# A change to a kernel

A Trainium2 kernel in raw Bass. Each change is traced through the code before it is run; then its result is given, and at the end why.

## The inputs

From the reference program:

~~~python
kernel_name = 'mk_prb_d2_jaxref_r8_1ff470'
~~~

The reference program's inputs, by name, type and shape:

~~~text
L0_attn_x: float32 [32, 256, 128]
L0_attn_Wq: float32 [128, 128]
L0_attn_bq: float32 [128]
L0_attn_Wk: float32 [128, 128]
L0_attn_bk: float32 [128]
L0_attn_Wv: float32 [128, 128]
L0_attn_bv: float32 [128]
L0_attn_Wo: float32 [128, 128]
L0_attn_bo: float32 [128]
L0_attn_g: float32 [16]
L0_attn_Wg1: float32 [64, 128]
L0_attn_bg1: float32 [64]
L0_attn_Wg2: float32 [16, 64]
L0_attn_bg2: float32 [16]
L0_ffn_Wr1: float32 [128, 32]
L0_ffn_br1: float32 [32]
L0_ffn_Wr2: float32 [32, 8]
L0_ffn_br2: float32 [8]
L0_ffn_Ws1: float32 [128, 512]
L0_ffn_bs1: float32 [512]
L0_ffn_Ws2: float32 [512, 128]
L0_ffn_bs2: float32 [128]
L0_ffn_We1: float32 [8, 128, 512]
L0_ffn_be1: float32 [8, 512]
L0_ffn_We2: float32 [8, 512, 128]
L0_ffn_be2: float32 [8, 128]
L1_attn_A_re: float32 [128, 64]
L1_attn_A_im: float32 [128, 64]
L1_attn_log_dt: float32 [128]
L1_attn_C_re: float32 [128, 64]
L1_attn_C_im: float32 [128, 64]
L1_attn_D: float32 [128]
L1_attn_W_out: float32 [128, 256]
L1_attn_b_out: float32 [256]
L1_attn_gamma: float32 [128]
L1_attn_beta: float32 [128]
L1_ffn_attn_nw: float32 [128]
L1_ffn_attn_nb: float32 [128]
L1_ffn_wg: float32 [128, 8]
L1_ffn_inter_w: float32 [8, 128, 512]
L1_ffn_inter_b: float32 [8, 512]
L1_ffn_output_w: float32 [8, 512, 128]
L1_ffn_output_b: float32 [8, 128]
L1_ffn_res_inter_w: float32 [128, 512]
L1_ffn_res_inter_b: float32 [512]
L1_ffn_res_output_w: float32 [512, 128]
L1_ffn_res_output_b: float32 [128]
L1_ffn_res_coef: float32 [128, 2]
~~~

## The kernel

This version passes the check below. Parts that the changes do not touch are left out, as marked.

~~~python
from contextlib import ExitStack, contextmanager
import numpy as np
import concourse.bass as bass
from concourse import mybir
F32 = mybir.dt.float32
F16 = mybir.dt.float16
ALU = mybir.AluOpType
ACT = mybir.ActivationFunctionType
AX = mybir.AxisListType
P = 128
B, T, D = 32, 256, 128
TOKENS = B * T
TILES = TOKENS // P
H, DK = 16, 8
# ... lines 15 to 23 left out
GROUPS = TILES // GROUP
# ... lines 25 to 27 left out
PAIRS = H // 2
# ... lines 29 to 57 left out
    def __init__(self, engine, sem, first=0):
        self.engine, self.sem, self.first, self.n = engine, sem, first, 0
# ... lines 60 to 74 left out
def wait_from(engine, sem, value):
    if isinstance(value, int) and value <= 0:
        return
    engine.wait_ge(sem, value)
def staggered(engine, steps, count=GROUPS, buffers=2):
    peeled = 4
    for i in range(peeled):
        for step, lag in steps:
            if i >= lag:
                step(i - lag, (i - lag) % buffers)
    with engine.Fori(0, (count - peeled) // buffers) as r:
        for u in range(buffers):
            for step, lag in steps:
                step(r * buffers + (u + peeled - lag), (u - lag) % buffers)
    for i in range(count, count + max(lag for _, lag in steps)):
        for step, lag in steps:
            if i - lag < count:
                step(i - lag, (i - lag) % buffers)
# ... lines 93 to 96 left out
        ps = ctx.enter_context(nc.psum_tensor("ps", [P, 8, 512], F32))
# ... lines 98 to 154 left out
    ps, cst, ident = m["ps"], m["cst"], m["ident"]
# ... lines 156 to 173 left out
        sem, block = ctx.enter_context(stage(nc, "k_",
            ("loaded", "dt", "args", "expo", "sine", "pair", "turned", "copied", "product", "taps",
                "zeroed", "cleaned", "blank", "numbered", "chain")))
# ... lines 177 to 320 left out
def norm_and_router(nc, a, m):
    ps, stream, xT, ident = m["ps"], m["stream"], m["xT"], m["ident"]
    with ExitStack() as ctx:
# ... lines 324 to 334 left out
        sem, block = ctx.enter_context(stage(nc, "n_",
            ("loaded", "ones", "kept", "xn_ready", "turned", "xT_ready", "hidden_ready", "relu_ready", "gelu_done",
                "logits_ready", "logits_copied", "stats", "moments", "raised", "rstd")))
# ... lines 338 to 346 left out
        def _(pool):
            def root(g, u):
                inverse_root(pool, sem, g, rstd[:, u], m["power"])
            def keep(g, u):
# ... lines 351 to 353 left out
            staggered(pool, [(root, 0), (keep, 1)])
        @block.vector
        def _(dve):
            dve.memset(hidden[R1:R1 + 1, :, :], 1.0).then_inc(sem["ones"], 1)
            def measure(g, u):
                moments(dve, sem, g, stream, g * GROUP, stats[:, u], mv[:, u], rstd[:, u], m["post"], EPS)
            def normalise(g, u):
# ... lines 361 to 367 left out
            def take_logits(g, u):
# ... lines 369 to 373 left out
            staggered(dve, [(measure, 0), (normalise, 1), (take_logits, 4)])
        @block.tensor
        def _(pe):
# ... lines 377 to 398 left out
            staggered(pe, [(turn, 0), (make_hidden, 1), (make_logits, 2)])
        @block.scalar
        def _(act):
# ... lines 402 to 415 left out
            staggered(act, [(take_xT, 0), (activate, 1)])
# ... lines 417 to 432 left out
    ps, cst, weights = m["ps"], m["cst"], m["weights"]
# ... lines 434 to 444 left out
        before = sb("before2", [P, E, TILES])
        lots = sb("lots", [P, 4, E])
        reached = sb("reached", [P, LOTS[0], E])
        sem, block = ctx.enter_context(stage(nc, "t_",
            ("loaded", "args", "expo", "gate", "gated", "mask", "counts", "chain")))
# ... lines 450 to 473 left out
            tt, ts = dve.tensor_tensor, dve.tensor_scalar
            dve.wait_ge(sem["gated"], 1)
            c.did(ts(m["gate"][:, :], m["gate"][:, :], gs[:, :], None, ALU.mult))
            softmax_parts(c, dve, (sem["expo"], 1), sem["args"], weights[:, :, 0:E], v[0], z, v[1])
            c.did(dve.memset(ones[:, :], 1.0))
            first_of(c, dve, mask1, z, v[0], v[4], jrev)
            c.did(ts(m["rowbuf"][:, :, ROW_E1], v[4][:, :], -1.0, float(E), ALU.mult, ALU.add))
            c.link(dve.scalar_tensor_tensor(z[:, :, :], mask1[:, :, :], -2.0, z[:, :, :], ALU.mult, ALU.add))
            first_of(c, dve, mask2, z, v[1], v[4], jrev)
            tt(chosen[:, :, :], mask1[:, :, :], mask2[:, :, :], ALU.add).then_inc(sem["mask"], 1)
            tt(v[2][:, :], v[1][:, :], v[0][:, :], ALU.subtract).then_inc(sem["args"], 1)
            dve.wait_ge(sem["expo"], 2)
            c.link(ts(v[3][:, :], v[2][:, :], 1.0, None, ALU.add))
            c.link(dve.reciprocal(v[3][:, :], v[3][:, :]))
            c.link(tt(v[2][:, :], v[2][:, :], v[3][:, :], ALU.mult))
            c.did(tt(m["rowbuf"][:, :, ROW_DW], v[3][:, :], v[2][:, :], ALU.subtract))
            c.did(dve.tensor_copy(m["rowbuf"][:, :, ROW_W2], v[2][:, :]))
            token = cst[:, C_TOKEN:C_TOKEN + TILES]
            c.did(ts(m["rowbuf"][:, :, ROW_ID], token, float(TOKENS), None, ALU.add))
            dve.wait_ge(sem["counts"], 1)
            places(c, dve, ps, ones, before, place, lots[:, 0, :])
            size, end, start, tmp = (lots[:, k, :] for k in range(4))
            c.link(ts(tmp, size, 1.0 / LOT, 0.5 - 0.5 / LOT, ALU.mult, ALU.add))
            c.link(ts(tmp, tmp, 1.5 * 2.0 ** 23, None, ALU.add))
            c.link(ts(tmp, tmp, -1.5 * 2.0 ** 23, None, ALU.add))
            c.link(dve.tensor_tensor_scan(end, ones[:, 0:E], tmp, 0.0, ALU.mult, ALU.add))
            c.link(tt(start, end, tmp, ALU.subtract))
            c.link(dve.scalar_tensor_tensor(place[:, :, :], start.unsqueeze(1).broadcast_to([P, TILES, E]),
                                            float(LOT), place[:, :, :], ALU.mult, ALU.add))
            for choice, mask in enumerate((mask1, mask2)):
                c.link(tt(z[:, :, :], mask[:, :, :], place[:, :, :], ALU.mult))
                c.link(dve.tensor_reduce(v[4][:, :], z[:, :, :], AX.X, ALU.add))
                c.link(dve.tensor_copy(m["slots"][:, choice, :], v[4][:, :]))
            n = LOTS[0]
            c.link(tt(reached[:, :, :], cst[:, C_COUNT:C_COUNT + n].unsqueeze(2).broadcast_to([P, n, E]),
                      end.unsqueeze(1).broadcast_to([P, n, E]), ALU.is_ge))
            c.link(dve.tensor_reduce(m["table"][:, :], reached[:, :, :], AX.X, ALU.add))
            c.link(ts(m["table"][:, :], m["table"][:, :], float(E - 1), None, ALU.min))
            c.did(dve.tensor_copy(m["table_int"][:, :], m["table"][:, :]))
def attention(nc, a, m):
    ps, stream, xT, ident, ident16 = m["ps"], m["stream"], m["xT"], m["ident"], m["ident16"]
    with ExitStack() as ctx:
        def sb(name, shape, dt=F32):
            return ctx.enter_context(nc.sbuf_tensor(name, shape, dt))
        wqkv = sb("wqkv", [P, 3 * D])
        wo = sb("wo", [D, D])
        xs = sb("xs", [P, 2, T])
        qk = sb("qk", [P, 2, 2 * D])
        sq = sb("sq", [P, 2, 2 * D])
        rn, guess, root = sb("rn", [P, 4 * H]), sb("guess", [P, 4 * H]), sb("root", [P, 4 * H])
        stack = [sb("q_stack", [P, 2 * H, 4, DK], F16), sb("k_stack", [P, 2 * H, 4, DK], F16)]
        stackT = [sb("q_stackT", [P, 2, 4, T], F16), sb("k_stackT", [P, 2, 4, T], F16)]
        vext = sb("vext", [P, 2, 2, H, VW])
        probs = sb("probs", [P, 2, 2, 2, T])
        oT = sb("oT", [P, 4, T])
        rsum = sb("rsum", [P, 2, H])
        on = sb("on", [P, 2, D])
        onT = sb("onT", [P, T])
        sem, block = ctx.enter_context(stage(nc, "a_",
            ("loaded", "v_zero", "v_ready", "xs_ready", "projected", "qkv_ready", "squared", "summed", "norms", "highs", "normal", "turned",
                "stacked", "rsum", "stackT_ready", "scores", "probs", "pv", "oT_ready", "out_turned", "on_ready",
                "on_turned", "onT_ready", "mixed", "added", "scattered")))
        xb = ps[:, 4:6, :]
        def take_stack(copy, which, par):
            copy(stackT[which][:, par, :, :], xb[:, which, :].bitcast(F16).rearrange("p (g t) -> p g t", t=T))\
                .then_inc(sem["stackT_ready"], 1)
        def over_batches(engine, body):
            body(0, 0)
            with engine.Fori(0, B // 2 - 2) as i:
                body(i * 2 + 1, 1)
                body(i * 2 + 2, 0)
            for b in range(B - 3, B):
                body(b, b % 2)
        def lacks(b, n):
            return isinstance(b, int) and not 0 <= b + n < B
        @block.sync
        def _(sp):
            sp.dma_start(wqkv[:, :], a["wqkv"]).then_inc(sem["loaded"], 16)
            sp.dma_start(wo[:, :], a["wo"]).then_inc(sem["loaded"], 16)
            sp.dma_start(m["packs"][:, :, :], a["experts0"][:, 0:E, :]).then_inc(m["packs_loaded"], 16)
        @block.tensor
        def _(pe):
            def project(b, par):
                pe.wait_ge(sem["xs_ready"], b + 1)
                for t in range(2):
                    ins = pe.matmul(xb[:, t, 0:3 * D], xs[:, par, P * t:P * t + P], wqkv[:, :], start=True, stop=True)
                ins.then_inc(sem["projected"], 1)
            def turn_stacks(b):
                pe.wait_ge(sem["stacked"], b + 1)
                wait_from(pe, sem["added"], b - 1)
                for which in range(2):
                    bank = xb[:, which, :].bitcast(F16)
                    for g in range(4):
                        for t in range(2):
                            ins = pe.transpose(bank[:, g * T + t * P:g * T + t * P + P],
                                               stack[which][:, t * H + 4 * g:t * H + 4 * g + 4, :, :]
                                               .rearrange("p h s d -> p (h s d)"), ident16[:, :])
                ins.then_inc(sem["turned"], 1)
            def score(b, par, p):
                if p == 0:
                    pe.wait_ge(sem["stackT_ready"], 2 * b + 2)
                wait_from(pe, sem["probs"], b * PAIRS + p - 1)
                for kt in range(2):
                    for j in range(2):
                        g, r = divmod(2 * p + j, 4)
                        rows = slice(32 * r, 32 * r + 32)
                        ins = pe.matmul(ps[:, 2 * (p % 2) + j, kt * T:kt * T + T],
                                        stackT[1][rows, par, g, kt * P:kt * P + P],
                                        stackT[0][rows, par, g, :], start=True, stop=True,
                                        tile_position=(32 * r, 0))
                ins.then_inc(sem["scores"], 1)
            def weigh(b, par, p):
                pe.wait_ge(sem["probs"], b * PAIRS + p + 1)
                if p % 4 == 0:
                    wait_from(pe, sem["oT_ready"], 2 * b - 1 + p // 4)
                for kt in range(2):
                    for j in range(2):
                        g, r = divmod(2 * p + j, 4)
                        ins = pe.matmul(ps[32 * r:32 * r + 32, 6 + g // 2, (g % 2) * T:(g % 2) * T + T],
                                        vext[:, par, kt, 2 * p + j, :], probs[:, p % 2, j, kt, :],
                                        start=(kt == 0), stop=(kt == 1), tile_position=(0, 32 * r),
                                        skip_group_check=True)
                ins.then_inc(sem["pv"], 1)
            def turn_out(b):
                pe.wait_ge(sem["oT_ready"], 2 * b + 2)
                if not lacks(b, 2):
                    pe.wait_ge(sem["qkv_ready"], b + 3)
                elif lacks(b, 1):
                    pe.wait_ge(sem["added"], B - 1)
                for t in range(2):
                    for g in range(4):
                        ins = pe.transpose(xb[:, t, P * g:P * g + P], oT[:, g, P * t:P * t + P], ident)
                ins.then_inc(sem["out_turned"], 1)
            def turn_normal(b):
                pe.wait_ge(sem["on_ready"], b + 1)
                for t in range(2):
                    ins = pe.transpose(xb[:, 0, P * t:P * t + P], on[:, t, :], ident)
                ins.then_inc(sem["on_turned"], 1)
            def mix(b):
                pe.wait_ge(sem["onT_ready"], b + 1)
                for t in range(2):
                    ins = pe.matmul(xb[:, 1, P * t:P * t + P], onT[:, P * t:P * t + P], wo[:, :],
                                    start=True, stop=True)
                ins.then_inc(sem["mixed"], 1)
            def body(b, par):
# ... lines 619 to 637 stand in the diff
            turn_stacks(0)
            score(0, 0, 0)
            project(1, 1)
            over_batches(pe, body)
            turn_out(B - 1)
            turn_normal(B - 1)
            mix(B - 1)
        @block.scalar
        def _(act):
            def slice_x(b, par):
                wait_from(act, sem["projected"], b - 1)
                act.copy(xs[:, par, :], xT[:, bass.ds(b * T, T)]).then_inc(sem["xs_ready"], 1)
            def take_k(b, par):
                act.wait_ge(sem["turned"], b + 1)
                take_stack(act.copy, 1, par)
            def body(b, par):
# ... lines 654 to 666 stand in the diff
            over_batches(act, body)
        @block.gpsimd
        def _(pool):
            def scatter(b):
                for t in range(2):
                    for choice in range(2):
                        scatter_tile(pool, m, 0, 2 * b + t, choice).then_inc(sem["scattered"], 16)
            for b in range(B):
                scatter(b)
            pool.wait_ge(sem["scattered"], 16 * 2 * TILES)
        @block.vector
        def _(dve):
            def take_qkv(b, par):
                dve.wait_ge(sem["projected"], b + 1)
                wait_from(dve, sem["pv"], (b - 1) * PAIRS)
                rows = m["rows"]
                wide = rows[:, R_BQKV:R_BQKV + 2 * D].unsqueeze(1).broadcast_to([P, 2, 2 * D])
                dve.tensor_tensor(qk[:, :, :], xb[:, :, 0:2 * D], wide, ALU.add)
                for t in range(2):
                    ins = dve.tensor_tensor(
                        vext[:, par, t, :, 0:DK],
                        xb[:, t, 2 * D:3 * D].rearrange("p (h d) -> p h d", d=DK),
                        rows[:, R_BQKV + 2 * D:R_BQKV + 3 * D].rearrange("p (h d) -> p h d", d=DK), ALU.add)
                ins.then_inc(sem["qkv_ready"], 1)
            def norms(b):
                dve.wait_ge(sem["qkv_ready"], b + 1)
                dve.tensor_tensor(sq[:, :, :], qk[:, :, :], qk[:, :, :], ALU.mult).then_inc(sem["squared"], 1)
                dve.wait_ge(sem["squared"], b + 1)
                dve.tensor_reduce(rn[:, :], sq[:, :, :].rearrange("p t (h d) -> p (t h) d", d=DK),
                                  AX.X, ALU.add).then_inc(sem["summed"], 1)
            def roots(b):
                dve.wait_ge(sem["summed"], b + 1)
                inverse_roots(Chain(dve, sem["norms"], b * ROOT_STEPS), rn, guess, root)
            def unit(b):
                dve.tensor_tensor(sq[:, :, :].rearrange("p t (h d) -> p (t h) d", d=DK),
                                  qk[:, :, :].rearrange("p t (h d) -> p (t h) d", d=DK),
                                  root[:, :].unsqueeze(2).broadcast_to([P, 4 * H, DK]),
                                  ALU.mult).then_inc(sem["normal"], 1)
            def split(b):
                dve.wait_ge(sem["normal"], b + 1)
                wait_from(dve, sem["turned"], b)
                highs = []
                for which, high in ((0, slice(0, 4, 2)), (1, slice(0, 4, 3))):
                    x3 = sq[:, :, :].rearrange("p t (w h d) -> p t w h d", w=2, d=DK)[:, :, which, :, :]
                    for t in range(2):
                        wide = x3[:, t].unsqueeze(2).broadcast_to([P, H, 2, DK])
                        highs.append((which, high, t, wide))
                for which, high, t, wide in highs:
                    ins = dve.tensor_copy(stack[which][:, t * H:t * H + H, high, :], wide)
                ins.then_inc(sem["highs"], 1)
                dve.wait_ge(sem["highs"], b + 1)
                for which, high, t, wide in highs:
                    low = slice(1, 4, 2) if which == 0 else slice(1, 3)
                    s = stack[which][:, t * H:t * H + H, :, :]
                    ins = dve.tensor_tensor(s[:, :, low, :], wide,
                                            s[:, :, 0:1, :].broadcast_to([P, H, 2, DK]), ALU.subtract)
                ins.then_inc(sem["stacked"], 1)
            def take_stacks(b, par):
                dve.wait_ge(sem["turned"], b + 1)
                take_stack(dve.tensor_copy, 0, par)
            def take_out(b, half):
                dve.wait_ge(sem["pv"], b * PAIRS + 4 * half + 4)
                wait_from(dve, sem["out_turned"], b)
                dve.tensor_copy(oT[:, 2 * half:2 * half + 2, :], ps[:, 6 + half, :].rearrange(
                    "p (g t) -> p g t", t=T)).then_inc(sem["oT_ready"], 1)
            def normalise(b):
                dve.wait_ge(sem["out_turned"], b + 1)
                o = xb[:, :, :].rearrange("p t (h e) -> p t h e", e=VW)
                dve.reciprocal(rsum[:, :, :], o[:, :, :, DK]).then_inc(sem["rsum"], 1)
                dve.wait_ge(sem["rsum"], b + 1)
                for t in range(2):
                    ins = dve.tensor_tensor(on[:, t, :].rearrange("p (h d) -> p h d", d=DK), o[:, t, :, 0:DK],
                                            rsum[:, t, :].unsqueeze(2).broadcast_to([P, H, DK]), ALU.mult)
                ins.then_inc(sem["on_ready"], 1)
            def gate(b):
                dve.wait_ge(sem["on_turned"], b + 1)
                dve.tensor_scalar(onT[:, :], xb[:, 0, 0:T], m["gate"][:, bass.ds(b, 1)], None, ALU.mult)\
                   .then_inc(sem["onT_ready"], 1)
            def add(b):
                dve.wait_ge(sem["mixed"], b + 1)
# ... lines 747 to 749 left out
            def body(b, par):
                if not lacks(b, 1):
                    take_qkv(b + 1, 1 - par)
                    norms(b + 1)
                if not lacks(b, -1):
                    normalise(b - 1)
                if not lacks(b, 1):
                    roots(b + 1)
                if not lacks(b, -1):
                    gate(b - 1)
                if not lacks(b, 1):
                    unit(b + 1)
                    split(b + 1)
                if not lacks(b, -1):
                    add(b - 1)
                take_out(b, 0)
                if not lacks(b, 1):
                    take_stacks(b + 1, 1 - par)
# ... lines 768 to 779 left out
            normalise(B - 1)
# ... lines 781 to 786 left out
    pe.matmul(m["ps"][:, 2, :], ones[:, :], flat, start=True, stop=True).then_inc(sem["counts"], 1)
# ... lines 788 to 800 left out
def grouped(nc, a, m, layer):
    ps, ident = m["ps"], m["ident"]
# ... lines 803 to 805 left out
    with ExitStack() as ctx:
# ... lines 807 to 818 left out
        sem, block = ctx.enter_context(stage(nc, f"r{layer}_",
            ["loaded", "own_ready", "turned", "x_ready", "upped", "hidden_ready", "downed",
                "first_ready", "picked", "weight_ready", "biased", "y_ready", "y_seen", "y_free"]
               + [f"rows{j}" for j in range(UNROLL)] + [f"sent{j}" for j in range(UNROLL)]))
# ... lines 823 to 835 left out
        def _(dve):
# ... lines 837 to 877 left out
            staggered(dve, [(get_own, 0), (take_x, 0), (put_y, 2)], lots, UNROLL)
        @block.gpsimd
        def _(pool):
# ... lines 881 to 892 left out
            staggered(pool, [(free, 2), (send, 0)], lots, UNROLL)
        @block.tensor
        def _(pe):
# ... lines 896 to 921 left out
            staggered(pe, [(turn, 0), (make_hidden, 1), (make_out, 2)], lots, UNROLL)
        @block.scalar
        def _(act):
# ... lines 925 to 934 left out
            staggered(act, [(activate, 0)], lots, UNROLL)
def shared(nc, a, m, layer):
    ps, stream, xT, weights, ident = m["ps"], m["stream"], m["xT"], m["weights"], m["ident"]
    act_func = (ACT.Silu, ACT.Gelu_apprx_tanh)[layer]
    choices = 2 - layer
    with ExitStack() as ctx:
# ... lines 941 to 948 left out
        sem, block = ctx.enter_context(stage(nc, f"e{layer}_",
            ("loaded", "upped", "hidden_ready", "downed", "bias_ready", "summed",
                "added", "chain", "routed0", "routed1", "stats", "moments", "raised", "rstd", "added_seen", "scattered")))
        y = m["y_dram"][layer][0:choices * TOKENS, :].rearrange("(c t p) d -> c p t d", c=choices, p=P)
        @block.sync
        def _(sp):
# ... lines 955 to 962 left out
            if layer == 0:
                staggered(sp, [(load_routed, 0)])
        @block.gpsimd
        def _(pool):
            def root(g, u):
                inverse_root(pool, sem, g, rstd[:, u], m["power"])
            if layer == 0:
                staggered(pool, [(root, 0)])
# ... lines 971 to 1011 left out
        def _(dve):
# ... lines 1013 to 1043 left out
            def measure(g, u):
# ... lines 1045 to 1047 left out
            def normalise(g, u):
# ... lines 1049 to 1052 left out
            staggered(dve, [(add_all, 0)] if layer else [(normalise, 2), (measure, 1), (add_all, 0)])
def add_routed(nc, m, out):
    stream = m["stream"]
    buffers = 4
    with ExitStack() as ctx:
        routed = ctx.enter_context(nc.sbuf_tensor("routed1", [P, buffers, GROUP, D], F32))
        sem, block = ctx.enter_context(stage(nc, "z_", ["added", "stored"] + [f"routed{u}" for u in range(buffers)]))
        y = m["y_dram"][1][0:TOKENS, :].rearrange("(t p) d -> p t d", p=P)
        @block.sync
        def _(sp):
# ... lines 1063 to 1065 left out
            staggered(sp, [(load, 0)], GROUPS, buffers)
        @block.vector
        def _(dve):
# ... lines 1069 to 1072 left out
            staggered(dve, [(add, 0)], GROUPS, buffers)
        @block.scalar
        def _(act):
# ... lines 1076 to 1079 left out
            staggered(act, [(store, 0)], GROUPS, buffers)
# ... lines 1081 to 1109 left out
    ps, xn, ident = m["ps"], m["xn"], m["ident"]
# ... lines 1111 to 1116 left out
        sem, block = ctx.enter_context(stage(nc, "c_",
            ("loaded0", "loaded1", "xc_ready", "convolved", "yb_ready", "turned", "placed")))
# ... lines 1119 to 1182 left out
def glu_and_norm(nc, a, m):
    ps, stream, ident, rows = m["ps"], m["stream"], m["ident"], m["rows"]
    y = m["xT"][:, :].rearrange("p (t h) -> p t h", h=D)
    with ExitStack() as ctx:
# ... lines 1187 to 1194 left out
        sem, block = ctx.enter_context(stage(nc, "g_",
            ("loaded", "staged", "turned", "yT_ready", "projected", "biased", "tanh", "gated", "stats", "moments", "raised", "rstd",
                "normal", "shifted", "scaled", "scaled_seen", "added")))
# ... lines 1198 to 1202 left out
        def _(pool):
# ... lines 1204 to 1214 left out
            staggered(pool, [(root, 1), (add, 2), (shift, 0)], GROUPS, 4)
        @block.tensor
        def _(pe):
# ... lines 1218 to 1224 left out
            def project(g, u):
                pe.wait_ge(sem["yT_ready"], g + 1)
                wait_from(pe, sem["biased"], g - 1)
                for k in range(GROUP):
                    ins = pe.matmul(ps[:, 2 + 2 * (u % 2) + k // 2, (k % 2) * 2 * D:(k % 2) * 2 * D + 2 * D],
                                    yT[:, u % 2, P * k:P * k + P], w_out[:, :], start=True, stop=True)
                ins.then_inc(sem["projected"], 1)
            staggered(pe, [(turn, 0), (project, 1)], GROUPS, 4)
        @block.scalar
        def _(act):
            def fix(g, u):
                wait_from(act, sem["turned"], g - 1)
                act.copy(ys[:, u % 2, :, :], y[:, bass.ds(g * GROUP, GROUP), :]).then_inc(sem["staged"], 1)
            def take_yT(g, u):
                act.wait_ge(sem["turned"], g + 1)
                wait_from(act, sem["projected"], g - 1)
                act.activation(yT[:, u % 2, :], ps[:, u % 2, :], ACT.Gelu_apprx_tanh).then_inc(sem["yT_ready"], 1)
            def gate(g, u):
                act.wait_ge(sem["biased"], g + 1)
                act.activation(glu[:, u, :, D:2 * D], glu[:, u, :, D:2 * D], ACT.Tanh, scale=0.5)\
                   .then_inc(sem["tanh"], 1)
            staggered(act, [(fix, 0), (take_yT, 1), (gate, 2)], GROUPS, 4)
        @block.vector
        def _(dve):
            def add_bias(g, u):
                wait_from(dve, sem["scaled"], g - 3)
                dve.wait_ge(sem["projected"], g + 1)
                dve.tensor_tensor(glu[:, u, :, :],
                                  ps[:, 2 + 2 * (u % 2):4 + 2 * (u % 2), :].rearrange("p k (j d) -> p (k j) d", d=2 * D),
                                  wide(R_BOUT, 2 * D), ALU.add).then_inc(sem["biased"], 1)
            def gate_and_measure(g, u):
                dve.wait_ge(sem["tanh"], g + 1)
                v = glu[:, u, :, 0:D]
                dve.scalar_tensor_tensor(v, glu[:, u, :, D:2 * D], 1.0, v, ALU.add, ALU.mult)\
                    .then_inc(sem["gated"], 1)
                dve.wait_ge(sem["gated"], g + 1)
                moments(dve, sem, g, v, 0, stats[:, u], mv[:, u], rstd[:, u], m["post"], 4 * EPS)
            def normalise(g, u):
                dve.wait_ge(sem["rstd"], g + 1)
                wait_from(dve, sem["added"], g - 1)
                for k in range(GROUP):
                    ins = dve.tensor_scalar(z[:, u % 2, k, :], glu[:, u, k, 0:D], mv[:, u, k, 0:1],
                                            rstd[:, u, k:k + 1], ALU.subtract, ALU.mult)
                ins.then_inc(sem["normal"], 1)
            def scale(g, u):
                dve.wait_ge(sem["normal"], g + 1)
                dve.tensor_tensor(z[:, u % 2, :, :], z[:, u % 2, :, :], wide(R_GAMMA, D), ALU.mult)\
                   .then_inc(sem["scaled"], 1)
            staggered(dve, [(normalise, 3), (gate_and_measure, 2), (scale, 3), (add_bias, 0)], GROUPS, 4)
def norm_and_gate1(nc, a, m):
    ps, stream, xn, xT, ident = m["ps"], m["stream"], m["xn"], m["xT"], m["ident"]
    with ExitStack() as ctx:
        def sb(name, shape, dt=F32):
            return ctx.enter_context(nc.sbuf_tensor(name, shape, dt))
        wg = sb("wg", [P, E + 2])
        nwb = sb("nwb", [P, 2])
        stats, mv, rstd = sb("stats3", [P, 2, GROUP, 6]), sb("mv3", [P, 2, GROUP, 2]), sb("rstd3", [P, 2, GROUP])
        z = sb("z3", [P, 2, GROUP, D])
        aT = sb("aT", [P, 2, GN])
        sem, block = ctx.enter_context(stage(nc, "q_",
            ("loaded", "stats", "moments", "raised", "rstd", "normal", "turned", "aT_ready", "kept", "kept_seen", "logits", "taken")))
        @block.sync
        def _(sp):
            sp.dma_start(wg[:, :], a["wg"]).then_inc(sem["loaded"], 16)
            sp.dma_start(nwb[:, :], a["nwb"]).then_inc(sem["loaded"], 16)
        @block.gpsimd
        def _(pool):
            def root(g, u):
                inverse_root(pool, sem, g, rstd[:, u], m["power"])
            def add_residual(g, u):
                tiles = stream[:, bass.ds(g * GROUP, GROUP), :]
                pool.tensor_tensor(tiles, tiles, xn[:, bass.ds(g * GROUP, GROUP), :], ALU.add)\
                    .then_inc(sem["kept"], 1)
            staggered(pool, [(root, 0), (add_residual, 0)])
        @block.vector
        def _(dve):
            def measure(g, u):
                moments(dve, sem, g, xn, g * GROUP, stats[:, u], mv[:, u], rstd[:, u], m["post"], EPS_NW)
            def normalise(g, u):
                dve.wait_ge(sem["rstd"], g + 1)
                wait_from(dve, sem["turned"], g - 1)
                for k in range(GROUP):
                    ins = dve.tensor_scalar(z[:, u, k, :], tile_of(xn, g * GROUP + k), mv[:, u, k, 0:1],
                                            rstd[:, u, k:k + 1], ALU.subtract, ALU.mult)
                ins.then_inc(sem["normal"], 1)
            def keep(g, u):
                dve.wait_ge(sem["normal"], g + 1)
                dve.wait_ge(sem["kept"], g + 1)
                dve.sem_inc(sem["kept_seen"], 1)
                dve.tensor_copy(xn[:, bass.ds(g * GROUP, GROUP), :], z[:, u, :, :])
            def take_logits(g, u):
                dve.wait_ge(sem["logits"], g + 1)
# ... lines 1317 to 1323 stand in the diff
            def turn(g, u):
                pe.wait_ge(sem["normal"], g + 1)
                wait_from(pe, sem["aT_ready"], g - 1)
                for k in range(GROUP):
                    ins = pe.transpose(ps[:, u, P * k:P * k + P], z[:, u, k, :], ident)
                ins.then_inc(sem["turned"], 1)
            def make_logits(g, u):
                pe.wait_ge(sem["aT_ready"], g + 1)
                wait_from(pe, sem["taken"], g - 1)
                for k in range(GROUP):
                    ins = pe.matmul(ps[:, 2 + u, (E + 2) * k:(E + 2) * (k + 1)], aT[:, u, P * k:P * k + P],
                                    wg[:, :], start=True, stop=True)
                ins.then_inc(sem["logits"], 1)
            staggered(pe, [(turn, 0), (make_logits, 1)])
        @block.scalar
        def _(act):
            act.wait_ge(sem["loaded"], 32)
            def take_aT(g, u):
                act.wait_ge(sem["turned"], g + 1)
                wait_from(act, sem["logits"], g - 1)
                act.activation(xT[:, bass.ds(g * GN, GN)], ps[:, u, :], ACT.Identity, bias=nwb[:, 1:2],
                               scale=nwb[:, 0:1])
                act.activation(aT[:, u, :], ps[:, u, :], ACT.Identity, bias=nwb[:, 1:2],
                               scale=nwb[:, 0:1]).then_inc(sem["aT_ready"], 1)
            staggered(act, [(take_aT, 0)])
def top1(nc, a, m):
    ps, cst, weights = m["ps"], m["cst"], m["weights"]
    with ExitStack() as ctx:
        def sb(name, shape, dt=F32):
            return ctx.enter_context(nc.sbuf_tensor(name, shape, dt))
        z, mask = sb("z4", [P, TILES, E]), sb("mask4", [P, TILES, E])
        place, before = sb("place", [P, TILES, E]), sb("before", [P, E, TILES])
        coef = sb("coef", [P, TILES, 2])
        slot = sb("slot4", [P, TILES, E])
        total = sb("total4", [P, E])
        token = cst[:, C_TOKEN:C_TOKEN + TILES]
        ones = sb("ones", [P, P])
        v = [sb(f"w{i}", [P, TILES]) for i in range(4)]
        sem, block = ctx.enter_context(stage(nc, "o_",
            ("args", "expo", "mask", "counts", "chain")))
        jrev = cst[:, C_JREV:C_JREV + E].unsqueeze(1).broadcast_to([P, TILES, E])
        wide = lambda t: t.unsqueeze(2).broadcast_to([P, TILES, E])
        @block.scalar
        def _(act):
            act.wait_ge(sem["args"], 1)
            act.activation(z[:, :, :], z[:, :, :], ACT.Exp).then_inc(sem["expo"], 1)
            act.wait_ge(sem["args"], 2)
            act.activation(coef[:, :, :], coef[:, :, :], ACT.Exp).then_inc(sem["expo"], 1)
        @block.tensor
        def _(pe):
            count(pe, m, sem, mask, ones)
        @block.vector
        def _(dve):
            c = Chain(dve, sem["chain"])
            tt = dve.tensor_tensor
            c.did(dve.memset(ones[:, :], 1.0))
            softmax_parts(c, dve, (sem["expo"], 1), sem["args"], weights[:, :, 0:E], v[0], z, v[1])
            softmax_parts(c, dve, (sem["expo"], 2), sem["args"], weights[:, :, E:E + 2], v[2], coef, v[3])
            first_of(c, dve, mask, z, v[0], v[1], jrev)
            dve.engine_nop().then_inc(sem["mask"], 1)
            rowbuf, ts = m["rowbuf"], dve.tensor_scalar
            c.did(ts(rowbuf[:, :, ROW_E1], v[1][:, :], -1.0, float(E), ALU.mult, ALU.add))
            c.did(ts(rowbuf[:, :, ROW_ID], token, float(TOKENS), None, ALU.add))
            c.did(dve.memset(rowbuf[:, :, ROW_W2], 0.0))
            dve.wait_ge(sem["counts"], 1)
            places(c, dve, ps, ones, before, place, total[:, :])
            c.link(tt(slot[:, :, :], mask[:, :, :], place[:, :, :], ALU.mult))
            c.link(dve.tensor_reduce(v[2][:, :], slot[:, :, :], AX.X, ALU.add))
            c.link(ts(v[3][:, :], v[2][:, :], float(CAP), None, ALU.is_lt))
            c.link(dve.scalar_tensor_tensor(v[2][:, :], rowbuf[:, :, ROW_E1], float(CAP), v[2][:, :],
                                            ALU.mult, ALU.add))
            c.link(tt(v[2][:, :], v[2][:, :], rowbuf[:, :, ROW_ID], ALU.subtract))
            c.link(tt(v[2][:, :], v[2][:, :], v[3][:, :], ALU.mult))
            c.link(tt(v[2][:, :], v[2][:, :], rowbuf[:, :, ROW_ID], ALU.add))
            c.did(dve.tensor_copy(m["slots"][:, 0, :], v[2][:, :]))
            c.did(dve.tensor_copy(m["table"][:, 0:LOTS[1]], cst[:, C_TABLE1:C_TABLE1 + LOTS[1]]))
            c.did(dve.tensor_copy(m["table_int"][:, 0:LOTS[1]], cst[:, C_TABLE1:C_TABLE1 + LOTS[1]]))
            c.link(dve.tensor_scalar(place[:, :, :], place[:, :, :], float(CAP), None, ALU.is_lt))
            c.did(tt(z[:, :, :], z[:, :, :], mask[:, :, :], ALU.mult))
            c.link(tt(place[:, :, :], place[:, :, :], wide(coef[:, :, 1]), ALU.mult))
# ... lines 1404 to 1463 left out
~~~

## The check

Each version is built for the chip and then run in the instruction-level simulator with its race detector on. The run must end, and the outputs must be finite and agree with the reference within bounds. A version can fail by a data race, a semaphore race, a deadlock, NaN or inf, wrong values, a read of memory that it has not written, or a refusal by the build. The simulator fills memory that was never written with NaN and refuses most reads of bytes that still belong to an earlier tile. The race detector takes semaphore waits and drains, with what follows from them, as order. Queue order serves between TensorE's matmuls and transposes, except in the row-tile case below; on another engine it does not order a compute instruction's write after an earlier compute instruction's read, whatever the distance. It also counts as data races, when nothing orders them, two engines on one PSUM bank and 32-partition quadrant, reads included; two matmuls from different row tiles of one tiling mode into one bank and quadrant; and two Pool instructions in which different Q7 cores both read or both write the same 16 partitions, the cores being counted from each operand's start partition. A wait on an engine's compute instruction covers its earlier compute instructions. Most reads of SBUF or PSUM bytes last written under another tensor's name are refused, padding included.

## Change 1, to the kernel above

~~~diff
--- before.py
+++ after.py
@@ -619,19 +619,19 @@
                 for p in range(PAIRS):
                     if p + 1 < PAIRS:
                         score(b, par, p + 1)
-                    elif not lacks(b, 1):
-                        score(b + 1, 1 - par, 0)
                     if p == 0 and not lacks(b, -1):
                         turn_out(b - 1)
                     if p == 3 and not lacks(b, -1):
                         turn_normal(b - 1)
                     if p == 5 and not lacks(b, -1):
                         mix(b - 1)
-                    if p == 6 and not lacks(b, 1):
+                    if p == 7 and not lacks(b, 1):
                         turn_stacks(b + 1)
-                    if p == PAIRS - 1 and not lacks(b, 2):
-                        project(b + 2, par)
                     weigh(b, par, p)
+                if not lacks(b, 2):
+                    project(b + 2, par)
+                if not lacks(b, 1):
+                    score(b + 1, 1 - par, 0)
             pe.wait_ge(sem["loaded"], 32)
             pe.wait_ge(sem["v_ready"], 1)
             project(0, 0)
@@ -654,13 +654,13 @@
                 for p in range(PAIRS):
                     if p == 4 and not lacks(b, 2):
                         slice_x(b + 2, par)
-                    if p == PAIRS - 1 and not lacks(b, 1):
-                        take_k(b + 1, 1 - par)
                     act.wait_ge(sem["scores"], b * PAIRS + p + 1)
                     wait_from(act, sem["pv"], b * PAIRS + p - 1)
                     act.activation(probs[:, p % 2, :, :, :].rearrange("p j k t -> p j (k t)"),
                                    ps[:, 2 * (p % 2):2 * (p % 2) + 2, :], ACT.Exp,
                                    scale=DK ** -0.5).then_inc(sem["probs"], 1)
+                if not lacks(b, 1):
+                    take_k(b + 1, 1 - par)
             slice_x(0, 0)
             slice_x(1, 1)
             take_k(0, 0)
@@ -1317,7 +1317,7 @@
                 dve.tensor_copy(m["weights"][:, bass.ds(g * GROUP, GROUP), 0:E + 2],
                                 ps[:, 2 + u, 0:GROUP * (E + 2)].rearrange("p (k e) -> p k e", e=E + 2))\
                    .then_inc(sem["taken"], 1)
-            staggered(dve, [(normalise, 1), (measure, 0), (keep, 1), (take_logits, 3)])
+            staggered(dve, [(normalise, 2), (measure, 0), (keep, 2), (take_logits, 4)])
         @block.tensor
         def _(pe):
             pe.wait_ge(sem["loaded"], 32)
~~~

### Trace

1. The diff, hunk by hunk.
   - Hunk 1 (PE `body` in `attention`): `score(b + 1, 1 - par, 0)` leaves the p=7 trip and goes after the loop. `turn_stacks(b + 1)` moves from p=6 to p=7. `project(b + 2, par)` moves from before `weigh(b, par, 7)` to after the loop, ahead of the moved score. PSUM banks 0-1 (scores) and 4-5 (`xb`); semaphores `stackT_ready`, `probs`, `xs_ready`, `projected`, `turned`, `scores`.
   - Hunk 2 (ACT `body`): `take_k(b + 1, 1 - par)` moves from before the p=7 exponential to after the loop. It reads bank 5 and writes `k_stackT`; semaphores `turned`, `stackT_ready`.
   - Hunk 3 (DVE of `norm_and_gate1`): lags of `normalise`, `keep` and `take_logits` go from 1, 1, 3 to 2, 2, 4. `mv3`, `rstd3`, `stats3`, `z3`, banks 0-3; semaphores `rstd`, `turned`, `kept`, `logits`, `taken`.

2. Does the new PE order still progress? Trip b=0: `score(0,0,0)` is in the prologue, and p=0..6 issue scores 1..7. At p=7 comes `turn_stacks(1)`, which waits `stacked` >= 2 and `wait_from(pe, sem["added"], b - 1)` with value 0, so no wait. `stacked` = 2 comes from `split(1)`, which stands before `take_out(0, 0)` in the DVE body and needs nothing of PE's p=7 trip. For a middle b=10, `turn_stacks(11)` waits `added` >= 10, met by `add(9)`. That needs `mixed` >= 10, from `mix(9)` at p=5. No cycle.

3. Then `weigh(0, 0, 7)` waits `probs` >= 8. The eighth exponential waits `scores` >= 8 (`score(0,0,7)`, issued at p=6) and `pv` >= 6. It no longer sits behind `take_k(1)`, so ACT reaches it. Afterwards ACT does `take_k(1)`, which needs `turned` >= 2. PE's `score(1, 1, 0)` needs `stackT_ready` >= 4, from `take_k(1)` and `take_stacks(1)`. All of these arrive, so the shift by itself does not hang on the printed lines.

4. Who owns banks 4 and 5 across the end of the body? `turn_stacks(1)` fills both: `bank = xb[:, which, :].bitcast(F16)`, with g up to 3 and t up to 1. That is 1024 fp16 elements, or 2048 bytes per partition, each whole bank. The readers are `take_stack(dve.tensor_copy, 0, par)` on bank 4 and `take_stack(act.copy, 1, par)` on bank 5. Each ends with `.then_inc(sem["stackT_ready"], 1)`.
   The next writer is `project(2, 0)`: `pe.matmul(xb[:, t, 0:3 * D], ...)` for t=0 and 1, columns 0..383 of both banks. Those columns overlap the first 1536 bytes of the transposes.

5. Question: what makes `project(2, 0)` wait for the two copies? Its only wait is `pe.wait_ge(sem["xs_ready"], b + 1)`, here `xs_ready` >= 3. That is incremented by `slice_x(2, 0)`, which ACT issues at p=4, before `take_k(1)` in ACT's program. A wait on an ACT instruction covers earlier ones, not a later one, so it says nothing of `take_k(1)`.

6. Could an earlier PE wait carry the order? Between `turn_stacks(1)` and `project(2, 0)` PE has only `weigh(0, 0, 7)`, with `pe.wait_ge(sem["probs"], b * PAIRS + p + 1)`, `probs` >= 8. The eighth exponential precedes `take_k(1)` on ACT after hunk 2, so this gives no cover either. Since p % 4 is 3, `weigh` has no `oT_ready` wait; and the copy `take_stacks(1)` on DVE is covered by neither `probs` nor `xs_ready`.
   `slice_x(2, 0)` itself waits `projected` >= 1, long met. So nothing on any path orders `project(2, 0)` after either copy.

7. How did the earlier order carry it? At p=7 `score(b + 1, 1 - par, 0)` came first, with `pe.wait_ge(sem["stackT_ready"], 2 * b + 2)`, value 4 for batch 1. `project(2, 0)` followed on the same PE queue, so both copies had finished. The prologue, printed after the body, keeps this shape: `score(0, 0, 0)` then `project(1, 1)`. The new body has `project(b + 2, par)` before the score, so the wait comes after the write.

8. Timing on the first trip, b=0. After `turn_stacks(1)` completes, `turned` = 2 releases both copies. PE meanwhile needs only `weigh(0,0,7)` and then writes bank 4 and bank 5. ACT may still be in the eighth exponential or just starting `take_k(1)`. That is a PE write against a DVE read on bank 4 and against an ACT read on bank 5, all partitions. The Trainium skill's PSUM page says the hardware does not arbitrate two engines on one bank and quadrant, and that they must be guarded by semaphore. The same holds for each b with `not lacks(b, 2)`: b=0 through b=29, the `Fori` trips included.

9. `sem["stackT_ready"]` itself: could increments of two batches mix? `turn_stacks(b + 2)` comes after `score(b + 1, ..., 0)`, which waited for both increments of batch b+1. Counting stays sound. DVE `take_qkv(2)` waits `projected` >= 3, which the early project merely reaches sooner.

10. Hunk 3, index check: `staggered` peels 4 trips, and lag 4 first applies at i=4, giving group 2r+u and buffer u; lag 2 gives group 2r+u+2 and buffer u. Both parities agree, and the epilogue runs `max(lag)` = 4 trips.

11. Does `measure(i)` now overwrite `mv[:, u]` and `rstd[:, u]` that `normalise(i - 2)` has just read, i=2 and slot 0? Queue order on DVE would not suffice. `moments` is left out, so its internal waits are not visible; `norm_and_router` also calls `measure(2)` directly after `normalise(0)` in its peeled trips with the default two-slot index, but that alone closes nothing. This remains open and is met later than `attention`, if layer 0 precedes as the layer names suggest.
    For `z`, `normalise(g)` waits `turned` >= g-1, which covers the transposes of g-2. The read by `keep(g - 2)` has `measure(g + 1)` in between, and again the waits inside it are unseen.

12. Progress in hunk 3: `take_logits(0)` at i=4 needs `logits` >= 1, that is PE's `turn(1)` then `make_logits(0)`. `normalise(1)` ran at i=3, so `turn(1)` can run. `make_logits(g)` waits `taken` >= g-1, and `take_logits(g - 2)` runs at trip g+2, before the trip g+4 that needs it. The gap between `normalise` and `take_logits` is 2, as before; no hang.

13. Weighing: the certain fault is hunk 1 together with hunk 2. `project(2, 0)` writes banks 4 and 5 with no wait reaching `take_stacks(1)` or `take_k(1)`, on the first body and on every schedule. Wrong values could follow, but the detector should report the unordered accesses first. Hunk 3 is only a possible fault. The forecast is a data race in PSUM.

Verdict before the run: it fails with a data race (chance of passing: 3 in 100).

### Result

The version failed with a data race.

~~~text
PsumBankConflict: PSUM bank conflict (core 0): DVE READ(ps) and the earlier PE WRITE(ps) both use PSUM bank 4, partitions 0-31, and nothing orders them: the earlier instruction is PE instruction #328 and engine DVE is only synchronized with PE instructions through #323.
Prior Instruction I-1273 :  PE Matmult wait:S[a_xs_ready]>=3 out=[dt.float32@ps_set+2048:[[4096, 128], [1, 384]]] in=[dt.float32@wqkv_set:[[384, 128], [1, 384]], dt.float32@xs_set:[[512, 128], [1, 128]]] start_tensor_calc=True stop_tensor_calc=True tile_size=(128, 128) tile_position=(0, 0) 
Current Instruction I-2671 : DVE TensorCopy wait:S[a_turned]>=2 out=[dt.float16@q_stackT_set+1024:[[2048, 128], [1, 1024]]] in=[dt.float16@ps_set+4096:[[8192, 128], [1, 1024]]]  update:S[a_stackT_ready]++1
~~~

## Trying a fix

Steps 4 to 7 found this: PE #328, waiting only for `a_xs_ready`>=3, is the t=0 matmul of `project(2, 0)`; the `a_turned`>=2 DVE copy is `take_stacks(1)`, ordered only through PE #323. Scoring first restores the `stackT_ready`>=4 wait, covering banks 4 and 5.

~~~diff
--- before.py
+++ after.py
@@ -629,8 +629,8 @@
                         turn_stacks(b + 1)
                     weigh(b, par, p)
+                if not lacks(b, 1):
+                    score(b + 1, 1 - par, 0)
                 if not lacks(b, 2):
                     project(b + 2, par)
-                if not lacks(b, 1):
-                    score(b + 1, 1 - par, 0)
             pe.wait_ge(sem["loaded"], 32)
             pe.wait_ge(sem["v_ready"], 1)
~~~

The score now waits for both stack copies before `project` writes their banks, and both stay after the loop. ACT reaches `take_k(b + 1)` without needing that score, so no wait cycle appears. The remaining risk is hunk 3: `measure` reuses slots just read by `normalise`. The likely internal waits of `moments` order this, as in `norm_and_router`, while the `normal` wait in `keep` protects `z` in the epilogue. A pass is likely. Chance of passing: 90 in 100.

The patched version passed the check.

The run confirms that putting the score first orders `project` after both stack copies. This cures the fault and adds no new wait. It gives up the projection's place ahead of the score in hunk 1; the other moves and the new lags stay. The forecast's reading of `moments` guesses at left-out lines. The pass does not prove hunk 3, which no run tested alone, and the patched version was not run on a chip.

## Why change 1 failed

The deciding rule, from the check and from the PSUM page of the Trainium skill, is that two engines may not be unordered on one bank and quadrant, reads included. Before the change, the next batch's score at p=7 waited for `2 * b + 2` on `stackT_ready` ahead of the projection on the same PE queue.

A chip would likely be harmed too (not run): collisions raise an error and corrupt reads, and the projection overwrites 1536 of the 2048 bytes per partition still to be copied.

The trace in hindsight. Steps 4 to 7 decided it and hold: the bank overlap, `xs_ready` >= 3 from p=4, `probs` >= 8 giving no cover, and the displaced `stackT_ready` wait. The run reported the DVE half of step 8; the ACT half on bank 5 has no reported pair.

One clause of step 8 is wrong: when PE writes, ACT cannot still be in the eighth exponential, because `weigh(0, 0, 7)` waits for `probs` >= 8 first; only `take_k(1)` can be open.

Step 11 rested on the unprinted `moments` and stayed open. Its `z` doubt closes in printed code: before `normalise(g)` rewrites the slot, `keep(g - 1)` waits `normal` >= g, from `normalise(g - 1)`, which follows `keep(g - 2)` on DVE. The doubt on `mv` and `rstd` does not close that way. The patched version keeps the changed lags and passed, so the detector found no fault there; that says nothing of a chip.

To carry over. When a matmul that overwrites a PSUM bank is moved ahead of another TensorE instruction, check whether that instruction's wait was what ordered the overwrite after the bank's readers on other engines.
